# A change to a kernel

A Trainium2 kernel in raw Bass. Each change is traced through the code before it is run; then its result is given, and at the end why.

## The inputs

From the reference program:

~~~python
kernel_name = 'mk_prb_d1_jaxref_r4_4aa810'
~~~

The reference program's inputs, by name, type and shape:

~~~text
L0_attn_hidden_states: float32 [4, 1024, 512]
L0_attn_Wq: float32 [512, 2048]
L0_attn_bq: float32 [2048]
L0_attn_Wcmp: float32 [512, 1]
L0_attn_bcmp: float32 [1]
L0_attn_Wk: float32 [512, 128]
L0_attn_bk: float32 [128]
L0_attn_Wv: float32 [512, 128]
L0_attn_bv: float32 [128]
L0_attn_Wlk: float32 [512, 2048]
L0_attn_blk: float32 [2048]
L0_attn_Wlv: float32 [512, 2048]
L0_attn_blv: float32 [2048]
L0_attn_qn_w: float32 [128]
L0_attn_kn_w: float32 [128]
L0_attn_Wo: float32 [2048, 512]
L0_attn_bo: float32 [512]
L0_ffn_input2: float32 [512, 512]
L0_ffn_scale: float32 []
L0_ffn_scale1: float32 []
~~~

## The kernel

This version passes the check below. Parts that the changes do not touch are left out, as marked.

~~~python
from contextlib import ExitStack
import concourse.bass as bass
from concourse import mybir
F32 = mybir.dt.float32
F32R = mybir.dt.float32r
BF16 = mybir.dt.bfloat16
F8 = mybir.dt.float8e4
ALU = mybir.AluOpType
ACT = mybir.ActivationFunctionType
NB, SEQ, HID, NH, D = 4, 1024, 512, 16, 128
NT = SEQ // 128
KT = HID // 128
NG = NH // 2
NU = NB * NG * NT
NTT = NB * NT
NEG = -1e30
GONE = -3e38
BIG = 3.4e38
RMS_EPS = 128 * 1e-6
SQD = float(D) ** 0.5
XR, QR = 4, 2
C_ID, C_MK, C_MG, C_SEL, C_M32, C_N = 0, 128, 512, 640, 672, 704
AHEAD = 9
FIRST_TILES = 7
FIRST, LAST = -AHEAD, NU + 6
SIGNALS = (
    "tr qk v s pt c wo xt bc et kv ct ff "
    "kscale hi_qk p sq el es put_v hi_c wohi hi_x b8 ew put_et css hi_ck c8 "
    "lo_qk rs raw t1 krest add ngr mc m8 ttr mr nm lo_c acc wolo bs ba xv xn wl dg lo_x "
    "eg re wm init nb cke cm crest cadd cks lo_ck bl rsc isc wk tab rs0 "
    "r4 rstd ckp norm t2 sh split bo bo0 ones newck e8 s8 sub sqs qb qd qs qn q8 "
    "d_c d_s d_g d_3 d_t d_kv d_w0 d_w1 d_k0 d_k1 d_ko d_q0 d_q1 d_v0 d_v1 d_h d_b0 d_b1 d_xs d_i0 d_i1 d_is "
    "d_r0 d_r1 d_r2 d_r3 d_r4 d_r5 d_r6 d_r7 "
    "d_a0 d_a1 d_a2 d_a3 d_a4 d_a5 d_a6 d_a7 d_o0 d_o1 d_o2 d_o3 d_o4 d_o5 d_o6 d_o7"
).split()
def units_of(u):
    return [u] if u % 8 == 0 else [u - 1, u] if u % 2 == 0 else [u, u - 1]
def width(u):
    return 32 * (u % 8 + 1)
def nloc(u):
    return 128 if u % 8 == 0 else 256
def first_key(u):
    return 128 if u % 8 == 0 else 0
def pblocks(u):
    return ([0] if u % 8 == 0 else [0, 1]) + ([2] if u % 8 < 4 else [2, 3])
def unit_at(s, lag):
    return s - lag if 0 <= s - lag < NU else None
def tile_base(t):
    return t - AHEAD if t < 8 else 64 * (t // 8 - 1) + 9 + 7 * (t % 8)
LAGS = {"stats": (0, 0, 0), "power": (0, 0, 0), "norm": (1, 1, 1), "turn": (2, 2, 3), "hi": (2, 2, 3), "lo": (2, 2, 3),
        "max": (2, 2, 3), "ew": (3, 3, 4), "wm": (3, 3, 4), "et": (3, 4, 6), "park": (3, 3, 4)}
BLOCK_LAGS = {"kv": (4, 5, 7), "put": (4, 5, 7), "rope": (5, 5, 7), "turn": (6, 7, 9), "hi": (6, 7, 9), "lo": (6, 7, 9)}
def tile_at(s, stage):
    for t in range(NTT):
        if tile_base(t) + LAGS[stage][min(t // 4, 2)] == s:
            return t
    return None
def block_at(s, stage):
    for k in range(NTT // 4):
        if tile_base(4 * k + 3) + BLOCK_LAGS[stage][min(k, 2)] == s:
            return k
    return None
def ffn_base(t):
    return 10 + 7 * t if t < 8 else tile_base(t) + 5
FFN_ORDER = sorted(range(NTT), key=ffn_base)
def ffn_pos(t):
    return FFN_ORDER.index(t)
def ffn_at(s, lag):
    for t in range(NTT):
        if ffn_base(t) + lag == s:
            return t
    return None
def weight_chunks():
    out = [("w", 0, c, c - AHEAD) for c in range(6)]
    for s in range(64):
        gi, i = s // 8, s % 8
        if i == 4:
            out += [("o", gi, 0, s), ("o", gi, 1, s)]
        if i != 4 and i != 7 and gi + 1 < NG:
            out.append(("w", gi + 1, i if i < 4 else i - 1, s))
    return out
CHUNKS = weight_chunks()
KEPT = 16 * 2 * 6
LANDED = []
for _q, (_kind, _, _c, _) in enumerate(CHUNKS):
    LANDED.append((LANDED[_q - 2] if _q >= 2 else 0) + (2 if _kind == "w" and _c < 4 else 1))
def w_index(gi, c):
    return gi * 6 + c
def o_index(gi, c):
    return gi * 2 + c
def build(nc, x, Wq, bq, Wcmp, bcmp, Wk, bk, Wv, bv, Wlk, blk, Wlv, blv, qnw, knw, Wo, bo,
          W2, sc0, sc1, consts, tabs, ctabs, out):
    ctx = ExitStack()
    def sb(name, shape, dt=F32):
        return ctx.enter_context(nc.sbuf_tensor(name, shape, dt))
    def ps(name, shape):
        return ctx.enter_context(nc.psum_tensor(name, shape, F32))
    with ctx:
        S = {name: ctx.enter_context(nc.semaphore("s_" + name)) for name in SIGNALS}
# ... lines 100 to 121 left out
        P = sb("P", [128, 2, 2, 512])
# ... lines 123 to 132 left out
        xt = sb("xt", [128, XR, 512])
        q8 = sb("q8", [128, QR, 512], BF16)
# ... lines 135 to 139 left out
        w2q = sb("w2q", [128, KT, 512], BF16)
        et = sb("et", [128, KT, 128])
# ... lines 142 to 151 left out
        xs = nc.dram_tensor("xs", (NTT, 2, 128, 512), F32, kind="Internal").ap()
        kept = nc.dram_tensor("kept", (NG, 6, 2, 128, 512), F32, kind="Internal").ap()
        kepto = nc.dram_tensor("kepto", (NG, 2, 2, 128, 512), F32, kind="Internal").ap()
        inis = nc.dram_tensor("inis", (NTT, 128, 512), F32, kind="Internal").ap()
# ... lines 156 to 158 left out
        wm = sb("wm", [128, 32])
# ... lines 160 to 176 left out
        bT = ps("bT", [128, 512])
        bS2 = ctx.enter_context(nc.psum_tensor("bS", [128, 2, 512], F32))
        bS = [bS2[:, 0], bS2[:, 1]]
        bP = [ps("bP0", [128, 512]), ps("bP1", [128, 512])]
        bY = ps("bY", [128, 512])
        ident = cst[:, C_ID:C_ID + 128]
        def flat(ap):
            return ap.rearrange("p a b c -> p (a b c)")
        def pair(ap):
            return ap.rearrange("p a b -> p (a b)")
        def f32(ap):
            return ap.bitcast(F32)
        def rows(t):
            return acc[:, t, :] if t < 8 else ini[:, t % 2, :]
        def rows_loaded(e, t):
            if t < 8:
                e.wait_ge(S["d_a%d" % t], 16)
            else:
                e.wait_ge(S["d_i%d" % (t % 2)], 16 * ((t - 8) // 2 + 3))
        def slot8(t):
            return min(t, NT)
        def bc(ap, n):
            return ap.rearrange("(a n) -> a n", a=1).broadcast_to([128, n])
        def qk_of(w, u):
            p = 2 - u % 2
            return w[:, :, 0:p + 1:p, :]
        def logits_of(t):
            return (bY if t >= FIRST_TILES else bS[1])[:, 0:128]
        def bias_of(u, h):
            n = 2 * (u // 8 % NG) + h
            return blT[:, n:n + 1]
        def mask_of(u):
            a = C_MK + 128 * (u % 8 > 0 and u % 2 == 0)
            return cst[:, a:a + nloc(u)]
        def w_halves(gi, c):
            w = gi % 2
            if c < 4:
                return wh[:, w, c, 0:512], wl[:, w, c, 0:512]
            k0 = 2 * (c - 4)
            return wh[:, w, k0:k0 + 2, 512:768], wl[:, w, k0:k0 + 2, 512:768]
        def kept_of(g, c, n):
            return kept[g, c, n] if c < 4 else kept[g, c, n].rearrange("p (k n) -> p k n", k=2)
        def weights_there(e, gi, parts):
            if gi < NG:
                e.wait_ge(S["split"], w_index(gi, parts[-1]) + 1)
            else:
                e.wait_ge(S["d_%s%d" % ("q" if parts[0] == 0 else "v", gi % 2)], 32 * len(parts) * (gi // 2 - 3))
        def wo_there(e, gi):
            if gi < NG:
                e.wait_ge(S["wolo"], o_index(gi, 1) + 1)
            else:
                e.wait_ge(S["d_h"], 64 * (gi - NG + 1))
        def run_sync(e):
# ... lines 230 to 251 left out
            def keep(gi, c):
                e.wait_ge(S["split"], w_index(gi, c) + 1)
                for n, half in enumerate(w_halves(gi, c)):
                    e.dma_start(kept_of(gi, c, n), f32(half)).then_inc(S["d_k%d" % (gi % 2)], 16)
            def keep_wo(gi, c):
                e.wait_ge(S["wolo"], o_index(gi, c) + 1)
                e.dma_start(kepto[gi, c, 0], f32(woh[:, c, :])).then_inc(S["d_ko"], 16)
                e.dma_start(kepto[gi, c, 1], f32(wol[:, c, :])).then_inc(S["d_ko"], 16)
            def fetch_w(gi, c):
                if c == 0:
                    e.wait_ge(S["qk"], 8 * (gi - 1))
                    e.wait_ge(S["v"], 8 * (gi - 1))
                    for w in range(2):
                        e.wait_ge(S["d_k%d" % w], KEPT * NG // 2)
                landed = S["d_%s%d" % ("q" if c < 4 else "v", gi % 2)]
                for n, half in enumerate(w_halves(gi, c)):
                    e.dma_start(f32(half), kept_of(gi % NG, c, n)).then_inc(landed, 16)
            def fetch_wo(gi):
                e.wait_ge(S["wo"], 8 * gi)
                e.wait_ge(S["d_ko"], 16 * 4 * NG)
                for c in range(2):
                    e.dma_start(f32(woh[:, c, :]), kepto[gi % NG, c, 0]).then_inc(S["d_h"], 16)
                    e.dma_start(f32(wol[:, c, :]), kepto[gi % NG, c, 1]).then_inc(S["d_h"], 16)
            def load_bias(gi):
                g = gi % NG
                if gi >= 2:
                    e.wait_ge(S["raw"], 8 * (gi - 1))
                for j, w in enumerate((bq, blk)):
                    for h in range(2):
                        o = g * 256 + h * 128
                        src = w[o:o + 128].rearrange("(a d) -> a d", a=1).broadcast_to([128, 128])
                        e.dma_start(br[:, gi % 2, h, j, :], src).then_inc(S["d_b%d" % (gi % 2)], 16)
            def load_acc(t):
                i = t % 8
                if t < 8:
                    e.dma_start(acc[:, i, :], x[0, i * 128:(i + 1) * 128, :]).then_inc(S["d_a%d" % i], 16)
                    return
                e.wait_ge(S["d_is"], 16 * (t - 7))
                e.wait_ge(S["d_o%d" % i], 16 * (t // 8))
                e.dma_start(acc[:, i, :], inis[t]).then_inc(S["d_a%d" % i], 16)
            def load_w2(kt):
                if kt >= 2:
                    e.wait_ge(S["c8"], kt - 1)
                e.dma_start(ini[:, kt % 2, :], W2[kt * 128:(kt + 1) * 128, :]).then_inc(S["d_i%d" % (kt % 2)], 16)
            def load_ini(t):
                if t < 10:
                    e.wait_ge(S["c8"], KT)
                else:
                    e.wait_ge(S["d_is"], 16 * (t - 9))
                e.dma_start(ini[:, t % 2, :], x[t // 8, (t % 8) * 128:(t % 8 + 1) * 128, :]).then_inc(
                    S["d_i%d" % (t % 2)], 16)
            def park_ini(t):
                e.wait_ge(S["init"], ffn_pos(t) + 1)
                e.dma_start(inis[t], ini[:, t % 2, :]).then_inc(S["d_is"], 16)
            def park_x(t):
                e.wait_ge(S["lo_x"], t + 1)
                e.dma_start(xs[t, 0], pair(f32(xsh[:, :, :]))).then_inc(S["d_xs"], 16)
                e.dma_start(xs[t, 1], pair(f32(xsl[:, :, :]))).then_inc(S["d_xs"], 16)
            def fetch_x(t):
                u = t // 8 * 64 - 8 + t % 8
                e.wait_ge(S["qk"], u + 1)
                e.wait_ge(S["v"], u + 1)
                e.wait_ge(S["d_xs"], 32 * (t - 7))
                e.dma_start(pair(f32(xh[:, t % 8])), xs[t, 0]).then_inc(S["d_r%d" % (t % 8)], 16)
                e.dma_start(pair(f32(xl[:, t % 8])), xs[t, 1]).then_inc(S["d_r%d" % (t % 8)], 16)
            def store(u):
                b, i = u // 64, u % 8
                if b == 0:
                    e.wait_ge(S["bo0"], i + 1)
                else:
                    e.wait_ge(S["acc"], u + 1)
                e.dma_start(out[b, i * 128:(i + 1) * 128, :], acc[:, i, :]).then_inc(S["d_o%d" % i], 16)
# ... lines 324 to 350 left out
            e.dma_start(blT[:, :], blv.rearrange("(h d) -> d h", d=128),
                        allow_slow_non_contiguous=True).then_inc(S["d_3"], 16)
            qnext = 6
            for s in range(FIRST, LAST):
# ... lines 355 to 358 left out
                if tile_at(s, "park") is not None and tile_at(s, "park") >= 8:
                    park_x(tile_at(s, "park"))
                if u6 is not None and (u6 // 8) % 8 == 7 and s < NU:
                    store(u6)
                if u8 is not None and (u8 // 8) % 8 == 7 and u8 + 8 < NU:
                    load_acc(u8 // 64 * 8 + 8 + u8 % 8)
                if u2 is not None and (u2 // 8) % 8 == 7 and u2 + 8 < NU:
                    fetch_x(u2 // 64 * 8 + 8 + u2 % 8)
                while qnext < len(CHUNKS) and CHUNKS[qnext][3] <= s + 1:
                    load_chunk(qnext)
                    qnext += 1
                for kind, gi, c, split_at in CHUNKS:
                    if kind == "w" and max(split_at, 0) + 2 == s:
                        keep(gi, c)
                    if kind == "o" and split_at + 1 == s:
                        keep_wo(gi, c)
                if s >= 56 and s % 8 < 6 and s // 8 + 1 < NU // 8:
                    fetch_w(s // 8 + 1, s % 8)
                if s % 8 == 6 and 0 < s // 8 + 1 < NU // 8:
                    load_bias(s // 8 + 1)
                if 2 <= s < 2 + KT:
                    load_w2(s - 2)
                t = ffn_at(s, 5)
                if t is not None and t >= 8:
                    park_ini(t)
                t = tile_at(s + 1, "stats")
                if t is not None and t >= 8:
                    load_ini(t)
            for u in range(NU - 7, NU):
                store(u)
            for i in range(NT):
                e.wait_ge(S["d_o%d" % i], 16 * NB)
        def run_tensor(e):
            free = {"T": None, "Y": None, "V": None}
            def x_there(u):
                if u < 8:
                    e.wait_ge(S["lo_x"], u + 1)
                elif u // 8 % NG == 0:
                    e.wait_ge(S["d_r%d" % (u % 8)], 32 * (u // 64))
            def proj_qk(u, half):
                gi, i, w = u // 8, u % 8, u // 8 % 2
# ... lines 400 to 411 left out
                if half == 1:
                    last.then_inc(S["qk"], 1)
            def proj_v(u):
                gi, i, w = u // 8, u % 8, u // 8 % 2
                if free["V"]:
                    e.wait_ge(S["lo_c"], free["V"])
                if i == 0:
                    weights_there(e, gi, (4, 5))
                x_there(u)
                for kt in range(KT):
# ... lines 422 to 425 left out
                    last = e.matmul(bVC[:, 0:256], al, b, start=False, stop=kt == KT - 1)
                last.then_inc(S["v"], 1)
            def tr(u):
                e.wait_ge(S["kscale"], u + 1)
                if free["T"]:
                    e.wait_ge(S[free["T"][0]], free["T"][1])
                for k in range(4):
                    last = e.transpose(bT[:, k * 128:(k + 1) * 128], raw[:, u % 2, k // 2, k % 2, :], ident)
                last.then_inc(S["tr"], 1)
                free["T"] = ("lo_qk", u + 1)
            def scores(u, h):
                b, i, C = u // 64, u % 8, width(u)
                if h == 0:
                    e.wait_ge(S["lo_qk"], u + 1)
                    if u == 0:
                        e.wait_ge(S["eg"], FIRST_TILES)
                    if b == 0 and i % 4 == 0:
                        e.wait_ge(S["lo_ck"], i // 4 + 1)
                    if i % 4 == 0 and b:
                        e.wait_ge(S["newck"], 2 * b - 1 + i // 4)
                if u >= 1:
                    e.wait_ge(S["es"], 2 * (u - 1) + h + 1)
                a, b_ = first_key(u), 256 + C
                q_, ql_ = qkh[:, h, 0, :], qkl[:, h, 0, :]
                kh = qkh[:, h, 1:5, :].rearrange("p a c -> p (a c)")[:, a:b_]
                kl = qkl[:, h, 1:5, :].rearrange("p a c -> p (a c)")[:, a:b_]
                e.matmul(bS[h][:, a:b_], q_, kh, start=True, stop=False)
                e.matmul(bS[h][:, a:b_], q_, kl, start=False, stop=False)
                e.matmul(bS[h][:, a:b_], ql_, kh, start=False, stop=True).then_inc(S["s"], 1)
            def turn_p(u, h):
                a = 2 * u + h
                e.wait_ge(S["norm"], a + 1)
                if a >= 2:
                    e.wait_ge(S["p"], a - 1)
                for n, k in enumerate(pblocks(u)):
                    last = e.transpose(bP[h][:, n * 128:(n + 1) * 128], P[:, u % 2, h, k * 128:(k + 1) * 128], ident)
                last.then_inc(S["pt"], 1)
            def values(u, h):
                b, i = u // 64, u % 8
                ts_ = units_of(u)
                if h == 0:
                    e.wait_ge(S["p"], 2 * u + 2)
                    e.wait_ge(S["put_v"], min(u + 3, NU))
                    if u + 3 >= NU:
                        e.wait_ge(S["lo_c"], u)
                    if i % 4 == 0:
                        e.wait_ge(S["css"], 2 * b + i // 4 + 1)
                    for n in range(i // 4 + 1):
                        c = slice((len(ts_) + n) * 128, (len(ts_) + n + 1) * 128)
                        e.matmul(bVC[:, 256:512], cv[:, b % 2, n, :], pt[:, :, c], start=n == 0, stop=False)
                dst = bVC[:, 256 + h * 128:384 + h * 128]
                for n, t in enumerate(ts_):
                    last = e.matmul(dst, v_[:, t % 4, h, :], pt[:, h, n * 128:(n + 1) * 128],
                                    start=False, stop=n == len(ts_) - 1 and h == 1)
                last.then_inc(S["c"], 1)
                free["V"] = u + 1
            def out_proj(u, h):
                if h == 0:
                    e.wait_ge(S["lo_c"], u + 1)
                    e.wait_ge(S[free["Y"][0]], free["Y"][1])
                    if u % 8 == 0:
                        wo_there(e, u // 8)
# ... lines 488 to 491 left out
                if h == 1:
                    last.then_inc(S["wo"], 1)
                    free["Y"] = ("acc", u + 1)
            def turn_x(t):
                e.wait_ge(S["xn"], t + 1)
                if free["T"]:
                    e.wait_ge(S[free["T"][0]], free["T"][1])
                for kt in range(KT):
                    last = e.transpose(bT[:, kt * 128:(kt + 1) * 128], xt[:, t % XR, kt * 128:(kt + 1) * 128], ident)
                last.then_inc(S["xt"], 1)
                free["T"] = ("lo_x", t + 1)
            def logits(t):
                e.wait_ge(S["dg"], t + 1)
                if t >= FIRST_TILES:
                    e.wait_ge(S[free["Y"][0]], free["Y"][1])
                    free["Y"] = ("eg", t + 1)
                elif t:
                    e.wait_ge(S["eg"], t)
                e.matmul(logits_of(t), minus1[:, :], dg[:, :], start=True, stop=True).then_inc(S["bc"], 1)
            def entries(t):
                e.wait_ge(S["wm"], t + 1)
                if free["Y"]:
                    e.wait_ge(S[free["Y"][0]], free["Y"][1])
                for kt in range(KT):
                    last = e.matmul(bY[:, kt * 32:(kt + 1) * 32], xt[:, t % XR, kt * 128:(kt + 1) * 128], wm[:, :],
                                    start=True, stop=True)
                last.then_inc(S["et"], 1)
                free["Y"] = ("put_et", t + 1)
            def ckv(k):
                e.wait_ge(S["put_et"], 4 * k + 4)
                e.wait_ge(S[free["Y"][0]], free["Y"][1])
                if k == 0:
                    e.wait_ge(S["d_kv"], 16 * 4)
                    e.wait_ge(S["nb"], 1)
                for kt in range(KT):
                    e.matmul(bY[:, 0:256], et[:, kt, :], wkv[:, kt, :], start=kt == 0, stop=False)
                e.matmul(bY[:, 0:256], minus1[0:1, :], bkv[:, :], start=False, stop=True).then_inc(S["kv"], 1)
                free["Y"] = ("css", k + 1)
            def turn_ck(k):
                e.wait_ge(S["cks"], k + 1)
                e.wait_ge(S[free["T"][0]], free["T"][1])
                e.transpose(bT[:, 0:128], ckr[:, 0:128], ident).then_inc(S["ct"], 1)
                free["T"] = ("lo_ck", k + 1)
            def ffn(t):
                e.wait_ge(S["q8"], 4 + ffn_pos(t) + 1)
                e.wait_ge(S[free["Y"][0]], free["Y"][1])
                for kt in range(KT):
                    last = e.matmul(bY[:, :], q8[:, ffn_pos(t) % QR, kt * 128:(kt + 1) * 128], w2q[:, kt, :],
                                    start=kt == 0, stop=kt == KT - 1)
                last.then_inc(S["ff"], 1)
                free["Y"] = ("init", ffn_pos(t) + 1)
            e.wait_ge(S["d_c"], 16)
            for s in range(FIRST, 0):
                if tile_at(s, "turn") is not None:
                    turn_x(tile_at(s, "turn"))
                    logits(tile_at(s, "turn"))
                if tile_at(s, "et") is not None:
                    entries(tile_at(s, "et"))
                if block_at(s, "kv") is not None:
                    ckv(block_at(s, "kv"))
            for s in range(LAST):
                u0, u1, u2, u3, u4, u5 = (unit_at(s, lag) for lag in range(6))
                if u0 is not None:
                    proj_qk(u0, 0)
                if block_at(s, "turn") is not None:
                    turn_ck(block_at(s, "turn"))
                if tile_at(s, "turn") is not None:
                    turn_x(tile_at(s, "turn"))
                if u2 is not None:
                    scores(u2, 0)
                    scores(u2, 1)
                if block_at(s, "kv") is not None:
                    ckv(block_at(s, "kv"))
                if tile_at(s, "et") is not None:
                    entries(tile_at(s, "et"))
                if ffn_at(s, 3) is not None:
                    ffn(ffn_at(s, 3))
                if u4 is not None:
                    values(u4, 0)
                    values(u4, 1)
                if tile_at(s, "turn") is not None:
                    logits(tile_at(s, "turn"))
                if u0 is not None:
                    proj_qk(u0, 1)
                if u1 is not None:
                    tr(u1)
                if u5 is not None:
                    out_proj(u5, 0)
                    out_proj(u5, 1)
                if u3 is not None:
                    turn_p(u3, 0)
                    turn_p(u3, 1)
                if u1 is not None:
                    proj_v(u1)
        def run_scalar(e):
            def hi_qk(u):
                e.wait_ge(S["tr"], u + 1)
                if u >= 1:
                    e.wait_ge(S["s"], 2 * (u - 1) + 2)
                e.activation(qk_of(qkh, u), bT[:, :].rearrange("p (h k c) -> p h k c", h=2, k=2),
                             ACT.Copy).then_inc(S["hi_qk"], 1)
            def put_p(u, h):
                n = len(pblocks(u)) * 128
                e.wait_ge(S["pt"], 2 * u + h + 1)
                if u >= 1:
                    e.wait_ge(S["c"], 2 * (u - 1) + h + 1)
                e.activation(pt[:, h, 0:n], bP[h][:, 0:n], ACT.Copy).then_inc(S["p"], 1)
            def squares(u):
                e.wait_ge(S["raw"], u + 1)
                if u >= 1:
                    e.wait_ge(S["sqs"], u)
                e.activation(sq[:, :, 0:128], raw[:, u % 2].rearrange("p a b c -> p (a b) c"), ACT.Square).then_inc(S["sq"], 1)
            def kscale(u):
                e.wait_ge(S["r4"], u + 1)
                e.wait_ge(S["add"], u + 1)
                e.wait_ge(S["krest"], u + 1)
                for h in range(2):
                    k_ = raw[:, u % 2, h, 1, :]
                    last = e.activation(k_, k_, ACT.Copy, scale=r4[:, u % 4, 2 * h + 1:2 * h + 2])
                last.then_inc(S["kscale"], 1)
            def exp_l(u, h):
                pl = P[:, u % 2, h, 0:nloc(u)]
                e.wait_ge(S["nm"], u + 1)
                e.activation(pl, pl, ACT.Exp, scale=r4[:, u % 4, 2 * h:2 * h + 1], bias=nm[:, u % 4, h, 1:2],
                             accum_out=su[:, u % 4, h, 1:2]).then_inc(S["el"], 1)
            def exp_8(u, h):
                e.wait_ge(S["nm"], u + 1)
                if u >= 2:
                    e.wait_ge(S["mr"], 2 * (u - 2) + 2)
                    e.wait_ge(S["s8"], u - 1)
                e.activation(e8[:, u % 2, h, :], mm[:, u % 4, h, 0:8], ACT.Exp, scale=r4[:, u % 4, 2 * h:2 * h + 1],
                             bias=nm[:, u % 4, h, 0:1]).then_inc(S["e8"], 1)
            def exp_s(u, h):
                C = width(u)
                e.wait_ge(S["nm"], u + 1)
                if u >= 2:
                    e.wait_ge(S["sub"], u - 1)
                e.activation(es[:, u % 2, h, 0:C], bS[h][:, 256:256 + C], ACT.Exp,
                             scale=r4[:, u % 4, 2 * h:2 * h + 1], bias=nm[:, u % 4, h, 0:1]).then_inc(S["es"], 1)
            def put_v(u):
                e.wait_ge(S["v"], u + 1)
                if u >= 3:
                    e.wait_ge(S["c"], 2 * (u - 3) + 2)
                e.activation(pair(v_[:, u % 4]), bVC[:, 0:256], ACT.Copy).then_inc(S["put_v"], 1)
            def hi_c(u):
                e.wait_ge(S["c"], 2 * u + 2)
                if u >= 2:
                    e.wait_ge(S["wo"], u - 1)
                if u == 0:
                    e.wait_ge(S["bl"], 1)
                for h in range(2):
                    last = e.activation(ch[:, u % 2, h, :], bVC[:, 256 + h * 128:384 + h * 128], ACT.Identity,
                                        bias=bias_of(u, h))
                last.then_inc(S["hi_c"], 1)
            def hi_wo(q):
                gi, c = CHUNKS[q][1:3]
                e.wait_ge(S["d_w%d" % (q % 2)], 16 * LANDED[q])
                if gi >= 1:
                    e.wait_ge(S["wo"], 8 * gi)
                    e.wait_ge(S["d_ko"], 64 * gi)
                e.activation(woh[:, c, :], wr[:, q % 2, :], ACT.Copy).then_inc(S["wohi"], 1)
            def hi_x(t):
                e.wait_ge(S["xt"], t + 1)
                if t >= 9:
                    e.wait_ge(S["d_xs"], 32 * (t - 8))
                dst = xh[:, t] if t < 8 else xsh[:, :, :]
                e.activation(pair(dst), bT[:, :], ACT.Copy).then_inc(S["hi_x"], 1)
            def cast_x(t):
                if t >= 8:
                    e.wait_ge(S["qd"], KT + (ffn_pos(t - 1) + 1 if t > 8 else 0))
                if t == 0:
                    e.wait_ge(S["isc"], 1)
                e.activation(a8[:, slot8(t), :], bT[:, :], ACT.Copy, scale=isc[:, 0:1], saturate=False)
                e.activation(b8[:, slot8(t), :], bT[:, :], ACT.Copy, scale=isc[:, 2:3],
                             saturate=False).then_inc(S["b8"], 1)
            def cast_w2(kt):
                e.wait_ge(S["d_i%d" % (kt % 2)], 16 * (kt // 2 + 1))
                if kt:
                    e.wait_ge(S["qd"], kt)
                e.activation(a8[:, NT, :], ini[:, kt % 2, :], ACT.Copy, scale=isc[:, 1:2], saturate=False)
                e.activation(b8[:, NT, :], ini[:, kt % 2, :], ACT.Copy, scale=isc[:, 3:4], saturate=False).then_inc(S["c8"], 1)
            def diagonal(t):
                e.wait_ge(S["wl"], t + 1)
                if t == 0:
                    e.wait_ge(S["d_c"], 16)
                if t >= 1:
                    e.wait_ge(S["bc"], t)
                e.activation(dg[:, :], ident, ACT.Copy, scale=smt[:, t % 2, 2:3]).then_inc(S["dg"], 1)
            def exp_w(t):
                e.wait_ge(S["eg"], t + 1)
                if t >= 2:
                    e.wait_ge(S["wm"], t - 1)
                e.activation(eg[:, t % 2, :], eg[:, t % 2, :], ACT.Exp, scale=-1.0, bias=smt[:, t % 2, 3:4], accum_out=smt[:, t % 2, 4:5])
                e.activation(smt[:, t % 2, 5:6], smt[:, t % 2, 2:3], ACT.Exp, bias=smt[:, t % 2, 3:4]).then_inc(S["ew"], 1)
            def put_et(t):
                e.wait_ge(S["et"], t + 1)
                if t >= 4:
                    e.wait_ge(S["kv"], t // 4)
                e.activation(et[:, :, (t % 4) * 32:(t % 4 + 1) * 32], bY[:, 0:128].rearrange("p (k c) -> p k c", k=KT),
                             ACT.Copy).then_inc(S["put_et"], 1)
            def put_kv(k):
                b = k // 2
                e.wait_ge(S["kv"], k + 1)
                if k >= 1:
                    e.wait_ge(S["ct"], k)
                    e.wait_ge(S["css"], k)
                e.activation(ckr[:, :], bY[:, 0:128], ACT.Copy)
                if b >= 2:
                    e.wait_ge(S["c"], 2 * (64 * (b - 1) - 1) + 1)
                e.activation(cv[:, b % 2, k % 2, :], bY[:, 128:256], ACT.Copy)
                e.activation(junk[:, :], bY[:, 0:128], ACT.Square, accum_out=sm[:, 12:13]).then_inc(S["css"], 1)
            def hi_ck(k):
                b = k // 2
                e.wait_ge(S["ct"], k + 1)
                if b >= 2:
                    e.wait_ge(S["newck"], 2 * (b - 1))
                c = slice((k % 2) * 128, (k % 2 + 1) * 128)
                if b == 0:
                    dst = qkh[:, :, 3 + k % 2, :]
                    src = bT[:, 0:128].unsqueeze(1).broadcast_to([128, 2, 128])
                else:
                    dst, src = ckh[:, c], bT[:, 0:128]
                e.activation(dst, src, ACT.Copy).then_inc(S["hi_ck"], 1)
# ... lines 715 to 721 left out
                if tile_at(s, "ew") is not None:
                    exp_w(tile_at(s, "ew"))
# ... lines 724 to 728 left out
                if tile_at(s, "et") is not None:
                    put_et(tile_at(s, "et"))
# ... lines 731 to 734 left out
                if tile_at(s, "ew") is not None:
                    exp_w(tile_at(s, "ew"))
# ... lines 737 to 743 left out
                if tile_at(s, "et") is not None:
                    put_et(tile_at(s, "et"))
# ... lines 746 to 773 left out
        def run_vector(e):
            def put_qk(u):
                e.wait_ge(S["qk"], u + 1)
                if u % 8 == 0:
                    e.wait_ge(S["d_b%d" % (u // 8 % 2)], 64 * (u // 16 + 1))
                if u >= 2:
                    e.wait_ge(S["tr"], u - 1)
                e.tensor_tensor(flat(raw[:, u % 2]), bQK[:, :], flat(br[:, u // 8 % 2]), ALU.add).then_inc(S["raw"], 1)
            def rope_a(u):
                e.wait_ge(S["raw"], u + 1)
                if u >= 1:
                    e.wait_ge(S["add"], u)
                else:
                    e.wait_ge(S["tab"], 1)
                e.tensor_tensor(t1[:, :, :, :], raw[:, u % 2, :, :, 0:64],
                                tA[:, :, u % 8, :].unsqueeze(1).broadcast_to([128, 2, 2, 64]), ALU.mult).then_inc(S["t1"], 1)
            def sum_qk(u):
                e.wait_ge(S["sq"], u + 1)
                if u == 0:
                    e.wait_ge(S["ones"], 1)
                if u >= 4:
                    e.wait_ge(S["r4"], u - 3)
                e.tensor_reduce(ss[:, u % 4], sq[:, :, :], mybir.AxisListType.X, ALU.add).then_inc(S["sqs"], 1)
            def rope_add(u):
                e.wait_ge(S["t1"], u + 1)
                e.wait_ge(S["t2"], u + 1)
                e.tensor_tensor(raw[:, u % 2, :, :, 0:64], t1[:, :, :, :], t2[:, :, :, :],
                                ALU.add).then_inc(S["add"], 1)
            def lo_qk(u):
                e.wait_ge(S["hi_qk"], u + 1)
                e.tensor_tensor(qk_of(qkl, u), bT[:, :].rearrange("p (h k c) -> p h k c", h=2, k=2),
                                f32(qk_of(qkh, u)), ALU.subtract).then_inc(S["lo_qk"], 1)
            def neg_r(u):
                e.wait_ge(S["r4"], u + 1)
                e.tensor_scalar(ngr[:, u % 4], r4[:, u % 4, 0:4:2], -1.0, None, ALU.mult,
                                ALU.bypass).then_inc(S["ngr"], 1)
            def mask_cmp(u):
                d_ = bS2[:, :, 256 + width(u) - 32:256 + width(u)]
                e.wait_ge(S["s"], 2 * u + 2)
                e.tensor_tensor(d_, d_, cst[:, C_M32:C_M32 + 32].unsqueeze(1).broadcast_to([128, 2, 32]),
                                ALU.add).then_inc(S["mc"], 1)
            def mask_max(u, h):
                e.wait_ge(S["s"], 2 * u + h + 1)
                if u >= 2:
                    e.wait_ge(S["pt"], 2 * (u - 2) + h + 1)
                e.tensor_tensor_reduce(P[:, u % 2, h, 0:nloc(u)], bS[h][:, first_key(u):256], mask_of(u), 1.0, GONE,
                                       ALU.add, ALU.max, mm[:, u % 4, h, 8:9]).then_inc(S["ttr"], 1)
            def max8(u, h):
                e.wait_ge(S["mc"], u + 1)
                e.max(mm[:, u % 4, h, 0:8], bS[h][:, 256:256 + width(u)]).then_inc(S["m8"], 1)
            def neg_max(u):
                m = mm[:, u % 4, :, 0:9:8]
                e.wait_ge(S["m8"], 2 * u + 2)
                e.wait_ge(S["ttr"], 2 * u + 2)
                if u % 8 == 0:
                    e.wait_ge(S["ngr"], u // 8 + 1)
                    by, first, r = NEG / 10, ALU.max, ngr[:, u % 4]
                else:
                    e.wait_ge(S["r4"], u + 1)
                    by, first, r = -1.0, ALU.mult, r4[:, u % 4, 0:4:2]
                e.scalar_tensor_tensor(out=nm[:, u % 4], in0=m, scalar=by, in1=r.unsqueeze(2).broadcast_to([128, 2, 2]),
                                       op0=first, op1=ALU.mult).then_inc(S["nm"], 1)
            def strike(u, h):
                C, a = width(u), 2 * u + h
                e.wait_ge(S["e8"], a + 1)
                e.wait_ge(S["es"], a + 1)
                if u >= 1:
                    e.wait_ge(S["sub"], u)
                e.match_replace(rp[:, h, 0:C], e8[:, u % 2, h, :], es[:, u % 2, h, 0:C], 0.0).then_inc(S["mr"], 1)
            def sum_8(u):
                e.wait_ge(S["e8"], 2 * u + 2)
                if u >= 4:
                    e.wait_ge(S["rs"], u - 3)
                e.tensor_reduce(su[:, u % 4, :, 0], e8[:, u % 2], mybir.AxisListType.X, ALU.add).then_inc(S["s8"], 1)
            def sums(u):
                e.wait_ge(S["s8"], u + 1)
                e.wait_ge(S["el"], 2 * u + 2)
                e.tensor_scalar(rs[:, u % 4], su[:, u % 4], 1e-9, None, ALU.max, ALU.bypass).then_inc(S["rs0"], 1)
            def inverse(u):
                e.wait_ge(S["s8"], u + 1)
                e.wait_ge(S["el"], 2 * u + 2)
                if u % 8 == 0:
                    e.wait_ge(S["rs0"], u // 8 + 1)
                e.reciprocal(rs[:, u % 4], (su if u % 8 else rs)[:, u % 4]).then_inc(S["rs"], 1)
            def lo_c(u):
                e.wait_ge(S["hi_c"], u + 1)
                for h in range(2):
                    last = e.scalar_tensor_tensor(out=cl[:, u % 2, h, :], in0=bVC[:, 256 + h * 128:384 + h * 128],
                                                  scalar=bias_of(u, h), in1=f32(ch[:, u % 2, h, :]), op0=ALU.add,
                                                  op1=ALU.subtract)
                last.then_inc(S["lo_c"], 1)
            def add_out(u):
                a = acc[:, u % 8, :]
                e.wait_ge(S["wo"], u + 1)
                if (u // 8) % 8 != 0:
                    e.wait_ge(S["acc"], u - 7)
                elif u < 64:
                    e.wait_ge(S["xn"], u + 1)
                else:
                    e.wait_ge(S["bo"], u // 64 * 8 + u % 8 - 7)
                if u < 64 and u + 5 >= ffn_base(u % 8) + 3:
                    e.wait_ge(S["init"], ffn_pos(u % 8) + 1)
                e.tensor_tensor(a, bY[:, :], a, ALU.add).then_inc(S["acc"], 1)
            def lo_wo(q):
                gi, c = CHUNKS[q][1:3]
                e.wait_ge(S["wohi"], o_index(gi, c) + 1)
                e.tensor_tensor(wol[:, c, :], wr[:, q % 2, :], f32(woh[:, c, :]), ALU.subtract).then_inc(S["wolo"], 1)
            def norm_stats(t):
                rows_loaded(e, t)
                if t >= 2:
                    e.wait_ge(S["xn"], t - 1)
                e.bn_stats(st[:, t % 2, 0:6], rows(t)).then_inc(S["bs"], 1)
                e.wait_ge(S["bs"], t + 1)
                e.bn_aggr(st[:, t % 2, 6:8], st[:, t % 2, 0:6]).then_inc(S["ba"], 1)
                e.wait_ge(S["ba"], t + 1)
                e.tensor_scalar(st[:, t % 2, 8:9], st[:, t % 2, 7:8], 1e-5, None, ALU.add, ALU.bypass).then_inc(S["xv"], 1)
            def normalise(t):
                xs = xt[:, t % XR, :]
                e.wait_ge(S["rstd"], t + 1)
                if t >= XR:
                    e.wait_ge(S["et"], t - XR + 1)
                e.tensor_scalar(xs, rows(t), st[:, t % 2, 6:7], st[:, t % 2, 9:10], ALU.subtract, ALU.mult).then_inc(S["xn"], 1)
                e.wait_ge(S["xn"], t + 1)
                if t >= 2:
                    e.wait_ge(S["ew"], t - 1)
                e.tensor_tensor_reduce(junkd[:, :], xs, wcb[:, :], 1.0, bcm[:, 0:1], ALU.mult, ALU.add,
                                       smt[:, t % 2, 2:3]).then_inc(S["wl"], 1)
            def lo_x(t):
                hi, lo = (xh[:, t], xl[:, t]) if t < 8 else (xsh[:, :, :], xsl[:, :, :])
                e.wait_ge(S["b8"], t + 1)
                if t >= 9:
                    e.wait_ge(S["d_xs"], 32 * (t - 8))
                e.tensor_tensor(pair(lo), bT[:, :], f32(pair(hi)), ALU.subtract).then_inc(S["lo_x"], 1)
            def group_max(t):
                e.wait_ge(S["bc"], t + 1)
                if t >= 2:
                    e.wait_ge(S["ew"], t - 1)
                e.tensor_tensor_reduce(eg[:, t % 2, :], logits_of(t), cst[:, C_MG:C_MG + 128], 1.0, -GONE, ALU.add, ALU.min,
                                       smt[:, t % 2, 3:4]).then_inc(S["eg"], 1)
            def excess(n):
                if n < KT:
                    e.wait_ge(S["c8"], n + 1)
                    a, b = a8[:, NT, :], b8[:, NT, :]
                else:
                    t = FFN_ORDER[n - KT]
                    e.wait_ge(S["b8"], t + 1)
                    a, b = a8[:, slot8(t), :], b8[:, slot8(t), :]
                if n:
                    e.wait_ge(S["qs"], n)
                e.tensor_scalar(qa[:, :], a, 240.0, -240.0, ALU.min, ALU.max)
                e.tensor_scalar(qb[:, :], b, 120.0, -120.0, ALU.min, ALU.max).then_inc(S["qb"], 1)
                e.wait_ge(S["qb"], n + 1)
                e.tensor_tensor(qb[:, :], b, qb[:, :], ALU.subtract).then_inc(S["qd"], 1)
            def rejoin(n):
                dst = w2q[:, n, :] if n < KT else q8[:, (n - KT) % QR, :]
                e.wait_ge(S["qd"], n + 1)
                if n >= KT + QR:
                    e.wait_ge(S["ff"], n - KT - QR + 1)
                e.scalar_tensor_tensor(out=dst, in0=qb[:, :], scalar=2.0, in1=qa[:, :], op0=ALU.mult,
                                       op1=ALU.add).then_inc(S["qs"], 1)
            def weights4(t):
                e.wait_ge(S["ew"], t + 1)
                e.reciprocal(smt[:, t % 2, 10:11], smt[:, t % 2, 4:5]).then_inc(S["re"], 1)
                e.wait_ge(S["re"], t + 1)
                if t >= 1:
                    e.wait_ge(S["et"], t)
                e.tensor_scalar(wm[:, :], cst[:, C_SEL:C_SEL + 32], smt[:, t % 2, 10:11], smt[:, t % 2, 5:6], ALU.mult,
                                ALU.mult).then_inc(S["wm"], 1)
            def init(t, s):
                a = rows(t)
                e.wait_ge(S["ff"], ffn_pos(t) + 1)
                e.wait_ge(S["xn"], t + 1)
                if t < 8:
                    done = [u for u in range(t, 64, 8) if u < s - 5]
                    if done:
                        e.wait_ge(S["acc"], done[-1] + 1)
                e.scalar_tensor_tensor(out=a, in0=bY[:, :], scalar=isc[:, 4:5], in1=a, op0=ALU.mult,
                                       op1=ALU.add).then_inc(S["init"], 1)
            def rope_ck(k):
                e.wait_ge(S["css"], k + 1)
# ... lines 954 to 967 left out
            def lo_ck(k):
                e.wait_ge(S["hi_ck"], k + 1)
                if k < 2:
                    lo, hi = qkl[:, :, 3 + k, :], qkh[:, :, 3 + k, :]
                    src = bT[:, 0:128].unsqueeze(1).broadcast_to([128, 2, 128])
                else:
                    c = slice((k % 2) * 128, (k % 2 + 1) * 128)
                    lo, hi, src = ckl[:, c], ckh[:, c], bT[:, 0:128]
                e.tensor_tensor(lo, src, f32(hi), ALU.subtract).then_inc(S["lo_ck"], 1)
# ... lines 977 to 992 left out
                if tile_at(s, "wm") is not None:
                    weights4(tile_at(s, "wm"))
# ... lines 995 to 1001 left out
            for s in range(LAST):
# ... lines 1003 to 1035 left out
                    if u2 % 8 == 0:
                        sums(u2)
                    inverse(u2)
                if u5 is not None:
                    add_out(u5)
                if tile_at(s, "stats") is not None:
                    norm_stats(tile_at(s, "stats"))
                if tile_at(s, "norm") is not None:
                    normalise(tile_at(s, "norm"))
                if tile_at(s, "wm") is not None:
                    weights4(tile_at(s, "wm"))
                if block_at(s, "rope") is not None:
                    rope_ck(block_at(s, "rope"))
                for q, c in enumerate(CHUNKS):
                    if c[0] == "o" and c[3] == s:
                        lo_wo(q)
                if u0 is not None and u0 % 8 == 0:
                    neg_r(u0)
                if ffn_at(s, 0) is not None:
                    excess(KT + ffn_pos(ffn_at(s, 0)))
                if ffn_at(s, 1) is not None:
                    rejoin(KT + ffn_pos(ffn_at(s, 1)))
                if 5 <= s < 5 + KT:
                    excess(s - 5)
                    rejoin(s - 5)
                if s == 0:
                    e.wait_ge(S["d_3"], 32)
                    e.tensor_scalar(blT[:, :], blT[:, :], 0.5, None, ALU.mult, ALU.bypass).then_inc(S["bl"], 1)
        def run_gpsimd(e):
            def power_qk(u):
                e.wait_ge(S["sqs"], u + 1)
                if u >= 4:
                    e.wait_ge(S["es"], 2 * (u - 4) + 2)
                    e.wait_ge(S["e8"], 2 * (u - 4) + 2)
                    e.wait_ge(S["el"], 2 * (u - 4) + 2)
                e.tensor_tensor(r4[:, u % 4], ss[:, u % 4], mh[:, 0:4], ALU.pow).then_inc(S["r4"], 1)
            def power_x(t):
                e.wait_ge(S["xv"], t + 1)
                e.tensor_tensor(st[:, t % 2, 9:10], st[:, t % 2, 8:9], mh[:, 0:1], ALU.pow).then_inc(S["rstd"], 1)
            def power_ck(k):
                e.wait_ge(S["cke"], k + 1)
                e.tensor_tensor(sm[:, 14:15], sm[:, 13:14], mh[:, 0:1], ALU.pow).then_inc(S["ckp"], 1)
            def rope_rest(u):
                kr = raw[:, u % 2, :, 1, 64:128]
                e.wait_ge(S["sq"], u + 1)
                e.tensor_tensor(kr, kr, wqk[:, :].unsqueeze(1).broadcast_to([128, 2, 64]),
                                ALU.mult).then_inc(S["krest"], 1)
            def keep_8(u):
                C = width(u)
                e.wait_ge(S["mr"], 2 * u + 2)
                if u >= 2:
                    e.wait_ge(S["pt"], 2 * (u - 2) + 2)
                e.tensor_tensor(P[:, u % 2, :, 256:256 + C], es[:, u % 2, :, 0:C], rp[:, :, 0:C],
                                ALU.subtract).then_inc(S["sub"], 1)
            def normalise_p(u, h):
                C, top_ = width(u), 128 * (u % 8 // 4 + 1)
                if h == 0 and C < top_:
                    if u >= 2:
                        e.wait_ge(S["pt"], 2 * (u - 2) + 2)
                    e.memset(P[:, u % 2, :, 256 + C:256 + top_], 0.0)
                pl, pc = P[:, u % 2, h, 0:nloc(u)], P[:, u % 2, h, 256:256 + C]
                if h == 0:
                    e.wait_ge(S["rs"], u + 1)
                    e.wait_ge(S["sub"], u + 1)
                e.tensor_scalar(pl, pl, rs[:, u % 4, h, 1:2], 0.5, ALU.mult, ALU.mult)
                e.tensor_scalar(pc, pc, rs[:, u % 4, h, 0:1], 0.5, ALU.mult, ALU.mult).then_inc(S["norm"], 1)
            def rope_b(u):
                e.wait_ge(S["raw"], u + 1)
                if u >= 1:
                    e.wait_ge(S["add"], u)
                else:
                    e.wait_ge(S["tab"], 1)
                for k in range(2):
                    d_, s_ = slice(32 * k, 32 * k + 32), slice(32 - 32 * k, 64 - 32 * k)
                    last = e.tensor_tensor(t2[:, :, :, d_], raw[:, u % 2, :, :, s_],
                                           tB[:, :, u % 8, d_].unsqueeze(1).broadcast_to([128, 2, 2, 32]), ALU.mult)
                last.then_inc(S["t2"], 1)
            def split(q):
                _, gi, c, _ = CHUNKS[q]
                h_, l_ = w_halves(gi, c)
                src = wr[:, q % 2, :] if c < 4 else wr[:, q % 2, :].rearrange("p (k n) -> p k n", k=2)
                e.wait_ge(S["d_w%d" % (q % 2)], 16 * LANDED[q])
                if gi >= 2:
                    e.wait_ge(S["qk"], 8 * (gi - 1))
                    e.wait_ge(S["v"], 8 * (gi - 1))
                    e.wait_ge(S["d_k%d" % (gi % 2)], KEPT * (gi // 2))
                e.tensor_scalar(h_, src, 1.0, 1.0, ALU.mult, ALU.mult).then_inc(S["sh"], 1)
                e.wait_ge(S["sh"], w_index(gi, c) + 1)
                e.tensor_tensor(l_, src, f32(h_), ALU.subtract).then_inc(S["split"], 1)
            def add_bo(t):
                a = acc[:, t % 8, :]
                if t < 8:
                    e.wait_ge(S["acc"], 56 + t + 1)
                    e.wait_ge(S["d_3"], 32)
                else:
                    e.wait_ge(S["d_a%d" % (t % 8)], 16 * (t // 8 + 1))
                e.tensor_tensor(a, a, bob[:, :], ALU.add).then_inc(S["bo0" if t < 8 else "bo"], 1)
            def quant_nan(n):
                dst = w2q[:, n, :] if n < KT else q8[:, (n - KT) % QR, :]
                e.wait_ge(S["qs"], n + 1)
                if n:
                    e.wait_ge(S["q8"], n)
                e.tensor_scalar(qn[:, :], dst, BIG / 450.0, 0.0, ALU.mult, ALU.mult).then_inc(S["qn"], 1)
                e.wait_ge(S["qn"], n + 1)
                e.tensor_tensor(dst, dst, qn[:, :], ALU.add).then_inc(S["q8"], 1)
            def new_ck(b, n):
                e.wait_ge(S["lo_ck"], 2 * b + n + 1)
                e.wait_ge(S["s"], 2 * (64 * b - 1) + 2)
                for dst, src in ((qkh, ckh), (qkl, ckl)):
                    s_ = f32(src[:, n * 128:(n + 1) * 128]).unsqueeze(1).broadcast_to([128, 2, 128])
                    last = e.tensor_copy(dst[:, :, 3 + n, :], s_)
                last.then_inc(S["newck"], 1)
            def tables():
                b8_ = [128, NT, 64]
# ... lines 1150 to 1210 left out
        def _(e):
            run_sync(e)
        @block.tensor
        def _(e):
            run_tensor(e)
        @block.scalar
        def _(e):
            run_scalar(e)
        @block.vector
        def _(e):
            run_vector(e)
        @block.gpsimd
        def _(e):
            run_gpsimd(e)
# ... lines 1225 to 1237 left out
    def table(pos):
        ang = pos.astype(f)[:, None] * inv[None, :].astype(f)
        co, si = np.cos(ang).astype(f), np.sin(ang).astype(f)
        both = np.stack([np.concatenate([co, co], 1), np.concatenate([-si, si], 1)])
        return np.ascontiguousarray(both.reshape(2, -1, 128, 64).transpose(0, 2, 1, 3))
    return c, table(np.arange(SEQ)), table(np.arange(1, SEQ // 4 + 1) * 4 - 1)
_INS = ["hidden_states", "Wq", "bq", "Wcmp", "bcmp", "Wk", "bk", "Wv", "bv", "Wlk", "blk", "Wlv", "blv",
        "qn_w", "kn_w", "Wo", "bo"]
def kernel(**inputs):
# ... lines 1247 to 1255 left out
    for name, v in given.items():
# ... lines 1257 to 1259 left out
        args.append(nc.dram_tensor("in_" + name, a.shape, mybir.dt.from_np(a.dtype), kind="ExternalInput").ap())
    out = nc.dram_tensor("out_0", (NB, SEQ, HID), F32, kind="ExternalOutput").ap()
# ... lines 1262 to 1265 left out
~~~

## The check

Each version is built for the chip and then run in the instruction-level simulator with its race detector on. The run must end, and the outputs must be finite and agree with the reference within bounds. A version can fail by a data race, a semaphore race, a deadlock, NaN or inf, wrong values, a read of memory that it has not written, or a refusal by the build. The simulator fills memory that was never written with NaN and refuses most reads of bytes that still belong to an earlier tile.

## Change 1, to the kernel above

~~~diff
--- before.py
+++ after.py
@@ -48,7 +48,7 @@
 def tile_base(t):
     return t - AHEAD if t < 8 else 64 * (t // 8 - 1) + 9 + 7 * (t % 8)
 LAGS = {"stats": (0, 0, 0), "power": (0, 0, 0), "norm": (1, 1, 1), "turn": (2, 2, 3), "hi": (2, 2, 3), "lo": (2, 2, 3),
-        "max": (2, 2, 3), "ew": (3, 3, 4), "wm": (3, 3, 4), "et": (3, 4, 6), "park": (3, 3, 4)}
+        "max": (2, 2, 3), "ew": (3, 3, 4), "wm": (3, 3, 4), "et": (3, 4, 5), "park": (3, 3, 4)}
 BLOCK_LAGS = {"kv": (4, 5, 7), "put": (4, 5, 7), "rope": (5, 5, 7), "turn": (6, 7, 9), "hi": (6, 7, 9), "lo": (6, 7, 9)}
 def tile_at(s, stage):
     for t in range(NTT):
@@ -61,7 +61,7 @@
             return k
     return None
 def ffn_base(t):
-    return 10 + 7 * t if t < 8 else tile_base(t) + 5
+    return 11 + 7 * t if t < 8 else tile_base(t) + 9
 FFN_ORDER = sorted(range(NTT), key=ffn_base)
 def ffn_pos(t):
     return FFN_ORDER.index(t)
@@ -202,6 +202,8 @@
             return w[:, :, 0:p + 1:p, :]
         def logits_of(t):
             return (bY if t >= FIRST_TILES else bS[1])[:, 0:128]
+        def entries_of(t):
+            return (bY if t < 8 else bT)[:, 0:128]
         def bias_of(u, h):
             n = 2 * (u // 8 % NG) + h
             return blT[:, n:n + 1]
@@ -378,7 +380,7 @@
                     load_bias(s // 8 + 1)
                 if 2 <= s < 2 + KT:
                     load_w2(s - 2)
-                t = ffn_at(s, 5)
+                t = ffn_at(s, 4)
                 if t is not None and t >= 8:
                     park_ini(t)
                 t = tile_at(s + 1, "stats")
@@ -510,13 +512,28 @@
                 e.matmul(logits_of(t), minus1[:, :], dg[:, :], start=True, stop=True).then_inc(S["bc"], 1)
             def entries(t):
                 e.wait_ge(S["wm"], t + 1)
-                if free["Y"]:
-                    e.wait_ge(S[free["Y"][0]], free["Y"][1])
+                bank = "Y" if t < 8 else "T"
+                if free[bank]:
+                    e.wait_ge(S[free[bank][0]], free[bank][1])
                 for kt in range(KT):
-                    last = e.matmul(bY[:, kt * 32:(kt + 1) * 32], xt[:, t % XR, kt * 128:(kt + 1) * 128], wm[:, :],
+                    last = e.matmul(entries_of(t)[:, kt * 32:(kt + 1) * 32], xt[:, t % XR, kt * 128:(kt + 1) * 128], wm[:, :],
                                     start=True, stop=True)
                 last.then_inc(S["et"], 1)
-                free["Y"] = ("put_et", t + 1)
+                free[bank] = ("put_et", t + 1)
+            def entries_ffn(t, f):
+                e.wait_ge(S["wm"], t + 1)
+                e.wait_ge(S[free["T"][0]], free["T"][1])
+                e.wait_ge(S["q8"], 4 + ffn_pos(f) + 1)
+                e.wait_ge(S[free["Y"][0]], free["Y"][1])
+                for kt in range(KT):
+                    c = slice(kt * 128, (kt + 1) * 128)
+                    m = e.matmul(entries_of(t)[:, kt * 32:(kt + 1) * 32], xt[:, t % XR, c], wm[:, :], start=True, stop=True)
+                    if kt == KT - 1:
+                        m.then_inc(S["et"], 1)
+                    last = e.matmul(bY[:, :], q8[:, ffn_pos(f) % QR, c], w2q[:, kt, :], start=kt == 0, stop=kt == KT - 1)
+                last.then_inc(S["ff"], 1)
+                free["T"] = ("put_et", t + 1)
+                free["Y"] = ("init", ffn_pos(f) + 1)
             def ckv(k):
                 e.wait_ge(S["put_et"], 4 * k + 4)
                 e.wait_ge(S[free["Y"][0]], free["Y"][1])
@@ -562,9 +579,11 @@
                     scores(u2, 1)
                 if block_at(s, "kv") is not None:
                     ckv(block_at(s, "kv"))
-                if tile_at(s, "et") is not None:
+                if tile_at(s, "et") is not None and ffn_at(s, 3) is not None:
+                    entries_ffn(tile_at(s, "et"), ffn_at(s, 3))
+                elif tile_at(s, "et") is not None:
                     entries(tile_at(s, "et"))
-                if ffn_at(s, 3) is not None:
+                elif ffn_at(s, 3) is not None:
                     ffn(ffn_at(s, 3))
                 if u4 is not None:
                     values(u4, 0)
@@ -687,7 +706,7 @@
                 e.wait_ge(S["et"], t + 1)
                 if t >= 4:
                     e.wait_ge(S["kv"], t // 4)
-                e.activation(et[:, :, (t % 4) * 32:(t % 4 + 1) * 32], bY[:, 0:128].rearrange("p (k c) -> p k c", k=KT),
+                e.activation(et[:, :, (t % 4) * 32:(t % 4 + 1) * 32], entries_of(t).rearrange("p (k c) -> p k c", k=KT),
                              ACT.Copy).then_inc(S["put_et"], 1)
             def put_kv(k):
                 b = k // 2
~~~

### Trace

1. The diff, hunk by hunk.
- `LAGS["et"]`: third value 6 becomes 5, for tiles t >= 8.
- `ffn_base`: `11 + 7 * t` below 8, `tile_base(t) + 9` above. It feeds `FFN_ORDER`, `ffn_pos`, `ffn_at`, and so the semaphores qs, qd, q8, ff, init and d_is.
- `entries_of(t)`: bY columns 0:128 below 8, else bT.
- run_sync: `park_ini` at lag 4 instead of 5 (ini to inis, d_is).
- `entries`: bank Y or T by t; `free[bank]` set to put_et.
- New `entries_ffn(t, f)`: interleaves the bT entry matmuls with the bY ffn matmuls; increments et and ff.
- Main tensor loop: `entries_ffn` if both are due, else one of them.
- `put_et`: reads `entries_of(t)` into et.

2. Interleaving, first trip. `tile_base(8)` = 64*0+9+0 = 9, so et for tile 8 is at step 14. `ffn_base(0)` = 11, so the ffn at lag 3 is also at 14, and `entries_ffn(8, 0)` is issued. It waits wm >= 9 (weights4(8) at step 13), then `free["T"]`. The last bT user is tr(12) from step 13, so that wait is lo_qk >= 13. hi_qk(12) comes before lo_qk(12) by its own wait, so both bT readers are done.

3. Can put_et collide with the rest of the interleaved group? et is incremented by the kt == 3 entry matmul, the last bT write. The ffn matmul that follows writes bY, another bank. The next bT writer is tr(13), which waits `free["T"]` = put_et >= 9. On bY, `start=kt == 0` clears only bY's bits, and each bT matmul starts its own completed group; clearing bits does not clear earlier columns' data. PSUM order closes, as do the operand rules: ScalarE may read fp32 in PSUM. The position of put_et relative to hi_qk in the scalar loop is left out, so whether that pair could block is not judged.

4. acc against the later ffn. `add_out` waits init when `u + 5 >= ffn_base(u % 8) + 3`. For tile 0 the bound is 14: u=8 gives 13, no wait; u=16 gives 21, wait init >= 1. If init runs at step 14 (that call is in left-out lines), `done` holds u < 9, so it waits acc >= 9, which add_out(8) at step 13 supplies. The two conditions match at that step.

5. Are the new ffn bases distinct? `ffn_at` returns the first t with `ffn_base(t) + lag == s`, so two tiles of equal base yield only one call.
- t = 0..7: 11, 18, 25, 32, 39, 46, 53, 60.
- t = 8..15: tile_base 9, 16, 23, 30, 37, 44, 51, 58, plus 9: 18, 25, 32, 39, 46, 53, 60, 67.

Seven values coincide: 8 with 1, 9 with 2, up to 14 with 7. The loop starts at t = 0, so tiles 8 to 14 are never returned at any lag. Before the change the lists were 10, 17, 24, ... and 14, 21, 28, ..., which are disjoint.

6. What `ffn_pos` gives. The sort is stable, so `FFN_ORDER` starts 0, 1, 8, 2, 9, 3, 10, 4. Hence `ffn_pos(1)` = 1, `ffn_pos(8)` = 2, `ffn_pos(2)` = 3. Position 2 is counted, yet the calls for it do not exist.

7. First effect, on VectorE's excess chain. `excess(0..3)` and `rejoin(0..3)` run at steps 5 to 8, `excess(4)` at 11, `rejoin(4)` at 12, `excess(5)` at 18, `rejoin(5)` at 19. At step 25 `ffn_at(25, 0)` returns 2, so `excess(4 + 3)` = `excess(7)` is issued. It waits `S["qs"]` >= 7, but rejoins 0 to 5 give 6. `rejoin(7)`, the next increment of qs, comes after `excess(7)` on the same queue. That wait can never pass.

8. Is anything blocked sooner? `cast_x(9)` waits `qd >= KT + ffn_pos(8) + 1` = 4 + 2 + 1 = 7. qd rises once per excess: n = 0..5 give 6, and the seventh would come from `excess(7)` at step 25. Tile 9 turns and is split with lag 3: base 16, so step 19. The b8 increment for tile 9 sits behind that qd wait in `cast_x(9)`. VectorE's `lo_x(9)` waits `b8` >= 10, and by the "lo" lag its step is 19 too, before step 25. So ScalarE waits for a later VectorE excess while VectorE waits for `cast_x(9)`. The exact placement of these calls inside the step is in left-out lines, but even if `lo_x(9)` did not block VectorE, step 7's own wait would.

9. Sync, independently. `park_ini` for tile 8 would be due when `ffn_at(s, 4)` = 8, at 22, but `ffn_at(22, 4)` returns 1 and the guard `t >= 8` skips it. In that step `tile_at(23, "stats")` is 10, since `tile_base(10)` = 23, and `load_ini(10)` waits `d_is >= 16 * (10 - 9)` = 16. No d_is increment was issued before; the first park left is tile 15 at step 67 + 4 = 71, behind this wait on the same queue. Sync also stops for ever.

10. Does TensorE get around it? After step 19 `turn_x`, tr and others need `free["T"]` = lo_x >= 10, which never comes. `entries_ffn(10, 2)` at step 28 needs q8 >= 4 + 3 + 1 = 8, while quantisation follows qs, stuck at 6. No engine supplies the missing counts.

11. Could a race be met before step 19? The main new accesses up to there are the bT entries of tile 8, ordered in steps 2 and 3, and the ffn of tile 0, whose q8 wait is >= 5 with `excess(4)` at step 11. ini slot 0 is not overwritten, since `load_ini(10)` never gets past its wait. The xt slots are still guarded by `e.wait_ge(S["et"], t - XR + 1)`. Nothing printed shows a race.

12. Weighing. The collision of `ffn_base` values drops the work for tiles 8 to 14 while the semaphore targets still count it. It is certain on every schedule: `cast_x(9)` at qd >= 7, `load_ini(10)` at d_is >= 16 and `excess(7)` at qs >= 7 are each unmeetable. Missing outputs would be wrong values, but the run cannot reach its end. The forecast is a deadlock, first felt around step 19.

Verdict before the run: it deadlocks (chance of passing: 2 in 100).

### Result

The version deadlocked.

~~~text
DeadlockException: Deadlock detected!
simulate(): machine quiescent with 15 timeline(s) still parked — deadlock:
  Core 0: DVE waits for ACT, ACT waits for DVE.
  Core 0: DVE is stuck at I-32248 (EventSemaphore, just before kernel.py:925): s_b8 (Sem123) is 9 and must be >= 10. ACT I-20562 (Activation, kernel.py:684) would add 1, but comes 1 instruction after I-20561, where ACT is stuck; 22 more instructions would add to it.
  Core 0: ACT is stuck at I-20561 (Activation, kernel.py:683): s_qd (Sem184) is 6 and must be >= 7. DVE I-32625 (TensorTensor, kernel.py:945) would add 1, but comes 239 instructions after I-32248, where DVE is stuck; 22 more instructions would add to it.
  Core 0: SP is stuck at I-237 (DMACopy, kernel.py:244): s_split (Sem174) is 21 and must be >= 22. PL I-45916 (TensorTensor, kernel.py:1143) would add 1, but comes 18 instructions after I-45889, where PL is stuck;
~~~

## Trying a fix

Step 5 found the colliding bases and step 8 this block: DVE at s_b8 9 of 10 is `lo_x(9)`, ACT at s_qd 6 of 7 is `cast_x(9)`. Bases must also lie two apart, since `excess` precedes `rejoin`; offset 5 gives that.

~~~diff
--- before.py
+++ after.py
@@ -62,5 +62,5 @@
     return None
 def ffn_base(t):
-    return 11 + 7 * t if t < 8 else tile_base(t) + 9
+    return 11 + 7 * t if t < 8 else tile_base(t) + 5
 FFN_ORDER = sorted(range(NTT), key=ffn_base)
 def ffn_pos(t):
~~~

The bases become 11, 18, ... and 14, 21, ..., so every tile is found and neighbours lie 3 or 4 apart. `excess(5)` for tile 8 comes at step 14, before `cast_x(9)` at 19. Parks fall at `tile_base(t) + 9`, before the loads that wait for them. The pairs `entries_ffn(8, 0)` to `entries_ffn(15, 7)` stay. The main risk is the unprinted order of `put_et` and `hi_qk`, now both on `bT` in one step. Chance of passing: 76 in 100.

The patched version passed the check.

The run confirms that distinct bases end the deadlock, and that `put_et` and `hi_qk` can share `bT`; nothing was run on a chip. The patch cures the fault and adds no wait. It takes back the later offset for tiles from 8 on, so `entries_ffn(17, 16)` and its like never arise. "neighbours lie 3 or 4 apart" holds up to 63; from tile 16 on they lie 7 or more apart.

## Why change 1 failed

`ffn_at` can return only one tile for a step, so `ffn_base` has to give every tile a value of its own. In groups of eight the bases rise by 7, so the two interleaved lists stay apart only if their remainders modulo 7 differ. Before the change these were 3 and 0.

The waits are unmeetable on any schedule, so a chip would hang too; the Trainium skill's page on debugging hangs names unsatisfiable semaphore waits as a cause.

The trace in hindsight. The forecast was right. Step 5 decided it, and step 8 gave the exact cycle. One detail is off: step 10 has qs stuck at 6, but `rejoin(5)` is called near the end of step 19, behind the point where DVE is parked, so in the run qs stayed at 5; the conclusion is unchanged. Step 9's wait in `load_ini(10)` was not reached: SP stopped earlier, at kernel.py:244, which is among the lines left out. `keep(3, 3)` at step 21 waits for the same split count, so SP could not have reached step 22. In the patched version `park_ini` for tile 8 is called at step 18, before `load_ini(10)`, so that fault is absent. Step 7's `excess(7)` block was not reached either. Steps 3, 4 and 8 left call placement to omitted lines; the message settles step 8, and the patched version, which keeps the bT entries, settles step 3's blocking doubt for the simulator only.

To carry over. When a schedule formula is shifted and a lookup returns the first match, list the steps for all tiles and check for equal values, since positions may still count the dropped tiles. For values one step apart, check that the consumer of the earlier item is issued before the producer of the next that waits on it.
